# A change to a kernel

A Trainium2 kernel in Tile for eight cores. Each change is traced through the code before it is run; then its result is given, and at the end why.

## The inputs

From the reference program:

~~~python
kernel_name = 'mk_conv_seq_d1_conv_nhwc512_d904c1'
_drawn_inputs = setup_float32
def setup_float32(seed: int = 0):
    np.random.seed(seed)
    _w = jnp.asarray
    def _rec_inputs():
        import jax
        import jax.numpy as jnp
        _gk = jax.random.key(0)
        x = 7.22e-05 + 1 * jax.random.normal(jax.random.fold_in(_gk, 1), (16, 32, 32, 512), jnp.float32)
        return x
    x = _rec_inputs()
    def _L0_conv_setup():
        import jax, jax.numpy as jnp
        import numpy as np
        N_HEADS = 8
        GROUPS = 32
        EPS = 1e-06
        def _group_norm(x, scale, bias):
            B, T, C = x.shape
            xg = x.reshape(B, T, GROUPS, C // GROUPS)
            mean = xg.mean(axis=(1, 3), keepdims=True)
            var = xg.var(axis=(1, 3), keepdims=True)
            xg = (xg - mean) * jax.lax.rsqrt(var + EPS)
            return xg.reshape(B, T, C) * scale + bias
        def _qkv_attention(qkv):
            bs, length, width = qkv.shape
            ch = width // (3 * N_HEADS)
            q, k, v = jnp.split(qkv, 3, axis=-1)
            scale = 1.0 / np.sqrt(np.sqrt(ch))
            q = (q * scale).reshape(bs * N_HEADS, length, ch)
            k = (k * scale).reshape(bs * N_HEADS, length, ch)
            v = v.reshape(bs * N_HEADS, length, ch)
            weight = jnp.einsum('btc,bsc->bts', q, k)
            weight = jax.nn.softmax(weight.astype(jnp.float32), axis=-1).astype(qkv.dtype)
            a = jnp.einsum('bts,bsc->btc', weight, v)
            return a.reshape(bs, length, -1)
        key = jax.random.key(0)
        ks = jax.random.split(key, 4)
        B, H, W, C = (16, 32, 32, 512)
        x = jax.random.normal(ks[0], (B, H, W, C), dtype=jnp.float32)
        norm_scale = jnp.ones((C,), dtype=jnp.float32)
        norm_bias = jnp.zeros((C,), dtype=jnp.float32)
        qkv_w = jax.random.normal(ks[1], (C, 3 * C), dtype=jnp.float32) / np.sqrt(C)
        qkv_b = jax.random.normal(ks[2], (3 * C,), dtype=jnp.float32) * 0.02
        proj_w = jax.random.normal(ks[3], (C, C), dtype=jnp.float32) / np.sqrt(C)
        proj_b = jnp.zeros((C,), dtype=jnp.float32)
        return {'x': x, 'norm_scale': norm_scale, 'norm_bias': norm_bias, 'qkv_w': qkv_w, 'qkv_b': qkv_b, 'proj_w': proj_w, 'proj_b': proj_b}
    _L0_conv_all = _L0_conv_setup()
    _L0_conv_in = {k: v for k, v in _L0_conv_all.items() if k in ('norm_scale', 'norm_bias', 'qkv_w', 'qkv_b', 'proj_w', 'proj_b', )}
    del _L0_conv_all
    return {
        "x": x,
        "L0_conv_norm_scale": _L0_conv_in["norm_scale"],
        "L0_conv_norm_bias": _L0_conv_in["norm_bias"],
        "L0_conv_qkv_w": _L0_conv_in["qkv_w"],
        "L0_conv_qkv_b": _L0_conv_in["qkv_b"],
        "L0_conv_proj_w": _L0_conv_in["proj_w"],
        "L0_conv_proj_b": _L0_conv_in["proj_b"],
    }
def setup_float32(seed=0):
    import zlib
    import numpy as np
    out = dict(_drawn_inputs(seed))
    spreads = {'L0_conv_norm_scale': (1.0, 0.6),
     'L0_conv_norm_bias': (0.0, 0.1),
     'L0_conv_proj_b': (0.0, 0.1)}
    factors = {'L0_conv_qkv_b': 8.0}
    for name, (base, spread) in spreads.items():
        noise = np.random.default_rng([zlib.crc32(name.encode()), seed]).standard_normal(out[name].shape)
        drawn = base * np.exp(spread * noise) if base else spread * noise
        out[name] = jnp.asarray(drawn.astype(out[name].dtype))
    for name, factor in factors.items():
        out[name] = (out[name] * factor).astype(out[name].dtype)
    return out
def setup_inputs():
    return {k: jnp.asarray(v).astype(jnp.bfloat16) for k, v in setup_float32(0).items()}
~~~

## The kernel

This version passes the check below.

~~~python
import contextlib
import concourse.bass as bass
from concourse import mybir
from concourse.kernels.custom_comms.operand import get_peer_info
from concourse.libnrt import PhysicalAddress, ArmIdentity
BF = mybir.dt.bfloat16
F32 = mybir.dt.float32
ALU = mybir.AluOpType
ACTF = mybir.ActivationFunctionType
ENG = mybir.EngineType
Z_MIN, Z_MAX = 1e-20, 1e20
NH = 16
GP = 3
VW = 66
def input_shard_spec():
    return {"x": (("core_a", "core_b", "hbm"), None, None, None)}
def kernel(tc, ins, outs):
    nc = tc.nc
    x = ins["x"].rearrange("b h w c -> (b h w) c")
    out = outs[0].rearrange("b h w c -> (b h w) c")
    gam, bet = ins["L0_conv_norm_scale"], ins["L0_conv_norm_bias"]
    qkv_w, qkv_b = ins["L0_conv_qkv_w"], ins["L0_conv_qkv_b"]
    proj_w, proj_b = ins["L0_conv_proj_w"], ins["L0_conv_proj_b"]
    stage = nc.dram_tensor("stage", [8, NH - 1, 128, 512], BF)
    stage_l = nc.dram_tensor("stage_l", [8, 2, 128, 256], BF)
    with tc.sbuf_pool(name="const", bufs=1) as cp, \
         contextlib.ExitStack() as ps_stack:
        wp = ps_stack.enter_context(tc.sbuf_pool(name="work", bufs=3))
        psS = ps_stack.enter_context(tc.psum_pool(name="psS", bufs=3))
        psF = ps_stack.enter_context(tc.psum_pool(name="psF", bufs=2))
        x_sb = [cp.tile([128, 4, 512], BF, name=f"x{i}") for i in range(4)]
        xb_all = cp.tile([128, NH, 512], BF, name="xb_all")
        xb = [xb_all[:, h] for h in range(NH)]
        wq = cp.tile([128, 4, 1536], BF, name="wq")
        wpj = cp.tile([128, 4, 512], BF, name="wpj")
        prow = cp.tile([16, 128], BF, name="prow")
        prm = cp.tile([128, 16], F32, name="prm")
        mhalf = cp.tile([128, 4], F32, name="mhalf")
        ident = cp.tile([128, 128], BF, name="ident")
        ones = cp.tile([128, 2], BF, name="ones")
        junk = cp.tile([128, 2], F32, name="junk")
        warm = cp.tile([128, 512], BF, name="warm")
        gavg = [cp.tile([128, 128], F32, name=f"gavg{b}") for b in range(2)]
        vb = cp.tile([128, 512], BF, name="vb")
        pb = cp.tile([128, 512], BF, name="pb")
        xT = [cp.tile([128, 4, 1024], BF, name=f"xT{b}") for b in range(2)]
        q_all = cp.tile([128, NH, 8, 128], BF, name="q_all")
        qd = [q_all[:, h] for h in range(NH)]
        k_all = cp.tile([128, NH, 4, 128], BF, name="k_all")
        kT = [k_all[:, h] for h in range(NH)]
        v_all = cp.tile([128, NH, 8, VW], BF, name="v_all")
        v = [v_all[:, h] for h in range(NH)]
        o = [cp.tile([128, 512], BF, name=f"o{h}") for h in range(NH - 1)]
        o_l = [cp.tile([128, 256], BF, name=f"ol{c}") for c in range(2)]
        rz = cp.tile([128, 2 * NH, 4], F32, name="rz")
        mv = [cp.tile([128, 4, 2], F32, name=f"mv{b}") for b in range(2)]
        ab = [cp.tile([128, 2, 4], F32, name=f"ab{b}") for b in range(2)]
        zok = cp.tile([128, 8 * NH], F32, name="zok")
        zcnt = cp.tile([128, 1], F32, name="zcnt")
        onesf = cp.tile([128, 128], F32, name="onesf")
        mine = cp.tile([16, 16], F32, name="mine")
        every = cp.tile([16, 8, 16], F32, name="every")
        flag = cp.tile([1, 1], F32, name="flag")
        flag_i = cp.tile([1, 1], mybir.dt.int32, name="flag_i")
        st1 = cp.tile([128, 4, 4, 6], F32, name="st1")
        xr = x.rearrange("(g t p) c -> g p t c", t=2, p=128)
        def load_x(eng, i):
            eng.dma_start(out=x_sb[i // 2][:, 2 * (i % 2):2 * (i % 2) + 2, :], in_=xr[i])
        wr = qkv_w.rearrange("(k p) n -> p k n", p=128)
        load_x(nc.sync, 0)
        load_x(nc.scalar, 1)
        nc.scalar.dma_start(out=prow[0:4, :], in_=gam.rearrange("(k p) -> k p", p=128))
        nc.scalar.dma_start(out=prow[4:8, :], in_=bet.rearrange("(k p) -> k p", p=128))
        nc.scalar.dma_start(out=prow[8:16, :], in_=qkv_b[0:1024].rearrange("(k p) -> k p", p=128))
        load_x(nc.sync, 2)
        load_x(nc.sync, 3)
        nc.sync.dma_start(out=wq[:, :, 0:512], in_=wr[:, :, 0:512])
        nc.sync.dma_start(out=wq[:, :, 512:1024], in_=wr[:, :, 512:1024])
        nc.sync.dma_start(out=wq[:, :, 1024:1536], in_=wr[:, :, 1024:1536])
        nc.sync.dma_start(out=vb[:], in_=qkv_b[1024:1536].partition_broadcast(128))
        nc.sync.dma_start(out=pb[:], in_=proj_b[:].partition_broadcast(128))
        nc.sync.dma_start(out=wpj[:], in_=proj_w.rearrange("(k p) n -> p k n", p=128))
        for i in range(4, 8):
            load_x(nc.sync, i)
        CY = 1.0 / 1.95
        class Clock:
            pe, act, dve = 0.0, 0.0, 0.0
            f_free = [0.0, 0.0]
            f_next = 0
            s_free = [0.0, 0.0, 0.0]
            s_next = 0
            rows = 128
        ck = Clock()
        def pe_run(cost, rows, after):
            ck.pe = max(ck.pe, after)
            if rows != ck.rows:
                ck.pe += 109
                ck.rows = rows
            ck.pe += cost
        def f_at():
            return ck.f_free[ck.f_next]
        def f_begin(after=0.0):
            ck.pe = max(ck.pe, after, f_at())
        def pe_step(cost):
            pe_run(cost, 128, 0.0)
        def f_end(dve_cost):
            ck.dve = max(ck.dve, ck.pe + 200) + dve_cost
            ck.f_free[ck.f_next] = ck.dve + 150
            ck.f_next ^= 1
            return ck.dve + 150
        def f_tile(shape, dt):
            return psF.tile(shape, dt, name="F", tag="F")
        def transpose_part(i):
            f_begin()
            ps = f_tile([128, 4, 128], BF)
            for k in range(4):
                nc.tensor.transpose(ps[:, k, :], x_sb[2 + i // 4][:, i % 4, k * 128:(k + 1) * 128], ident[:])
            pe_step(512 * CY)
            nc.vector.tensor_copy(xT[1][:, :, i * 128:(i + 1) * 128], ps[:])
            f_end(340)
            yield 263
        def stat_part(i):
            for k in range(2 * (i % 2), 2 * (i % 2) + 2):
                nc.vector.bn_stats(st1[:, k, i // 2, :], xT[1][:, k, (i // 2) * 256:(i // 2) * 256 + 256])
            ck.dve = max(ck.dve, ck.pe) + 660
            yield 20
        def var_of(mean, e2, var):
            nc.scalar.activation(var, mean, ACTF.Square)
            nc.vector.scalar_tensor_tensor(var, e2, 1e-6, var, ALU.add, ALU.subtract)
            nc.vector.tensor_scalar(var, var, 1e-6, None, ALU.max)
        def scale_offset(b, mg, rs):
            nc.vector.tensor_tensor(ab[b][:, 0, :], rs, prm[:, 0:4], ALU.mult)
            nc.vector.tensor_tensor(mg, mg, rs, ALU.mult)
            nc.vector.tensor_tensor(ab[b][:, 1, :], prm[:, 4:8], mg, ALU.subtract)
        def stat_end():
            for k in range(4):
                nc.vector.bn_aggr(mv[1][:, k, :], st1[:, k, :, :])
            m2 = wp.tile([128, 4], F32, name="m2")
            nc.vector.tensor_tensor(m2[:], mv[1][:, :, 0], mv[1][:, :, 0], ALU.mult)
            nc.vector.tensor_tensor(mv[1][:, :, 1], mv[1][:, :, 1], m2[:], ALU.add)
            ck.dve = max(ck.dve, ck.pe) + 1200
            stat_done.append(ck.dve + 200)
            yield 20
        stat_done = []
        def chain1():
            f_begin(stat_done[0])
            gp = f_tile([128, 4, 2], F32)
            nc.tensor.matmul(gp[:], gavg[1][:], mv[1][:], start=True, stop=True)
            gs = cp.tile([128, 4, 2], F32, name="gs1")
            mg = cp.tile([128, 4], F32, name="mg1")
            var = cp.tile([128, 4], F32, name="var1")
            nc.vector.tensor_copy(gs[:], gp[:])
            nc.vector.tensor_tensor(var[:], gs[:, :, 0], gs[:, :, 0], ALU.mult)
            nc.vector.scalar_tensor_tensor(var[:], gs[:, :, 1], 1e-6, var[:], ALU.add, ALU.subtract)
            nc.vector.tensor_scalar(var[:], var[:], 1e-6, None, ALU.max)
            nc.gpsimd.tensor_tensor(var[:], var[:], mhalf[:], ALU.pow)
            nc.vector.tensor_tensor(mg[:], gs[:, :, 0], prm[:, 0:4], ALU.mult)
            late.extend([mg, var])
            pe_step(300)
            f_end(700)
            ck.dve += 1000
            yield 300
        late = []
        def chain1_end():
            scale_offset(1, late[0][:], late[1][:])
            ck.dve += 500
            yield 20
        def normalise(b, k, t0, t1):
            nc.vector.tensor_scalar(xT[b][:, k, t0:t1], xT[b][:, k, t0:t1], ab[b][:, 0, k:k + 1],
                                    ab[b][:, 1, k:k + 1], ALU.mult, ALU.add)
            ck.dve = max(ck.dve, ck.pe) + 160 + (t1 - t0) * 0.3
        def normalise1(k):
            normalise(1, k, 0, 1024)
            yield 20
        def qk_tile(which, h):
            b, t0 = h // 8, (h % 8) * 128
            f_begin()
            ps = f_tile([128, 4, 128], F32)
            for j in range(4):
                col = which * 512 + j * 128
                for k in range(4):
                    nc.tensor.matmul(ps[:, j, :], wq[:, k, col:col + 128], xT[b][:, k, t0:t0 + 128],
                                     start=(j == 0 and k == 0), stop=(j == 3 and k == 3), skip_group_check=True)
                pe_step(512 * CY)
                if j < 3:
                    yield 263
            bias = prm[:, 8 + which * 4:12 + which * 4].unsqueeze(2)
            if which == 1:
                f_end(605)
                for j0, j1 in ((0, 1), (1, 4)) if h == 0 else ((0, 4),):
                    nc.vector.tensor_tensor(kT[h][:, j0:j1, :], ps[:, j0:j1, :],
                                            bias[:, j0:j1].to_broadcast([128, j1 - j0, 128]), ALU.add)
            else:
                q5 = qd[h][:].rearrange("p (j r) t -> p j r t", r=2)
                nc.vector.tensor_tensor(q5[:, :, 0, :], ps[:], bias.to_broadcast([128, 4, 128]), ALU.add)
                f_end(605)
                for d, s in ((64, 0), (0, 64)):
                    nc.vector.tensor_copy(q5[d:d + 64, :, 1, :], q5[s:s + 64, :, 0, :])
                    ck.dve += 210
            qk_done[h] = ck.dve + 150
            yield 263
        def v_tile(h):
            b, t0 = h // 8, (h % 8) * 128
            f_begin()
            ps = f_tile([128, 512], F32)
            for k in range(4):
                nc.tensor.matmul(ps[:], xT[b][:, k, t0:t0 + 128], wq[:, k, 1024:1536], start=(k == 0), stop=(k == 3))
                pe_step(512 * CY)
                if k < 3:
                    yield 263
            nc.vector.tensor_tensor(v[h][:, :, 0:64], ps[:].rearrange("p (a c) -> p a c", c=64),
                                    vb[:].rearrange("p (a c) -> p a c", c=64), ALU.add)
            v_done[h] = f_end(605)
            yield 263
        pt, exp_done, qk_done, v_done, last = {}, {}, {}, {}, {}
        def s_pair(p):
            hh, j = p // 4, p % 4
            h, th = hh // 2, hh % 2
            ps = psS.tile([128, 2, 512], F32, name="S", tag="S")
            for r in range(2):
                nc.tensor.matmul(ps[:, r, :], kT[h][64 * r:64 * r + 64, j, :],
                                 qd[h][64 * r:64 * r + 64, 4 * th:4 * th + 4, :], start=True, stop=True)
            if j == 0:
                pt[hh] = wp.tile([128, 4, 2, 512], BF, name="pt", bufs=4)
            nc.scalar.activation(pt[hh][:, j, :, :], ps[:], ACTF.Exp, scale=0.125)
            pe_run(512 * CY, 64, ck.s_free[ck.s_next])
            ck.act = max(ck.act, ck.pe + 200) + 905
            exp_done[p] = ck.s_free[ck.s_next] = ck.act + 150
            ck.s_next = (ck.s_next + 1) % 3
        a_t, aT_t = {}, {}
        tr_ready, pj_ready = {}, {}
        def av_at(hh, j=3):
            return max(exp_done[4 * hh + j], f_at(), v_done[hh // 2])
        def av_mm(ps, hh, j):
            h = hh // 2
            for r in range(2):
                for tt in range(4):
                    c = (tt ^ r) * 128
                    nc.tensor.matmul(ps[:, tt, 0:65], pt[hh][:, j, r, c:c + 128], v[h][:, 2 * j + r, 0:65],
                                     start=(j == 0 and r == 0 and tt == 0), stop=(j == 3 and r == 1 and tt == 3),
                                     skip_group_check=True)
        def av_norm(ps, hh):
            h, th = hh // 2, hh % 2
            if th == 0:
                a_t[h] = wp.tile([128, 8, 64], BF, name="a")
            nc.vector.reciprocal(rz[:, hh, :].unsqueeze(2), ps[:, :, 64:65])
            nc.vector.tensor_tensor(a_t[h][:, 4 * th:4 * th + 4, :], ps[:, :, 0:64],
                                    rz[:, hh, :].unsqueeze(2).to_broadcast([128, 4, 64]), ALU.mult)
        def av_half(hh):
            f_begin(av_at(hh))
            ps = f_tile([128, 4, 128], F32)
            for j in range(4):
                av_mm(ps, hh, j)
                pe_step(8 * 33.4)
                if j < 3:
                    yield 0
            av_norm(ps, hh)
            done = f_end(555)
            if hh % 2:
                tr_ready[hh // 2] = done
            yield 0
        def last_tr(th, ps):
            av = a_t[NH - 1][:].rearrange("p a c -> p (a c)")
            for k in range(2):
                nc.tensor.transpose(ps[:, k, :], av[:, (2 * th + k) * 128:(2 * th + k + 1) * 128], ident[:])
            last[th] = wp.tile([128, 2, 128], BF, name=f"aTl{th}", bufs=1)
            nc.vector.tensor_copy(last[th][:], ps[:])
        def last_pj(th, c, ps):
            for k in range(2):
                nc.tensor.matmul(ps[:], last[th][:, k, :], wpj[:, 2 * th + k, c * 256:c * 256 + 256],
                                 start=(th == 0 and k == 0), stop=(th == 1 and k == 1))
        def finish_last():
            last_tr(0, f_tile([128, 2, 128], BF))
            av = f_tile([128, 4, 128], F32)
            av_mm(av, 2 * NH - 1, 0)
            av_mm(av, 2 * NH - 1, 1)
            pj = [psS.tile([128, 256], F32, name=f"pj{c}", tag="S") for c in range(2)]
            for c in range(2):
                last_pj(0, c, pj[c])
            av_mm(av, 2 * NH - 1, 2)
            av_mm(av, 2 * NH - 1, 3)
            av_norm(av, 2 * NH - 1)
            rzf = rz[:].rearrange("p a b -> p (a b)")
            nc.vector.tensor_scalar(zok[:], rzf, Z_MIN, None, ALU.is_ge)
            nc.vector.scalar_tensor_tensor(zok[:], rzf, Z_MAX, zok[:], ALU.is_le, ALU.mult, accum_out=zcnt[:])
            last_tr(1, psS.tile([128, 2, 128], BF, name="trl", tag="S"))
            for c in range(2):
                last_pj(1, c, pj[c])
                nc.vector.tensor_tensor(o_l[c][:], pj[c][:], xb[NH - 1][:, c * 256:c * 256 + 256], ALU.add)
            cnt = f_tile([128, 16], F32)
            nc.tensor.matmul(cnt[:], onesf[:], zcnt[:].to_broadcast([128, 16]), start=True, stop=True)
            nc.vector.tensor_scalar(mine[:], cnt[0:16, :], 128.0 * 8 * NH - 0.5, None, ALU.is_ge)
        def tr_tile(h):
            f_begin(tr_ready[h])
            ps = f_tile([128, 4, 128], BF)
            av = a_t.pop(h)[:].rearrange("p a c -> p (a c)")
            for k in range(4):
                nc.tensor.transpose(ps[:, k, :], av[:, k * 128:(k + 1) * 128], ident[:])
            aT_t[h] = wp.tile([128, 4, 128], BF, name="aT")
            nc.vector.tensor_copy(aT_t[h][:], ps[:])
            pe_step(512 * CY)
            pj_ready[h] = f_end(340)
            yield 263
        def pj_tile(h):
            f_begin(pj_ready[h])
            ps = f_tile([128, 512], F32)
            at = aT_t.pop(h)
            for k in range(4):
                nc.tensor.matmul(ps[:], at[:, k, :], wpj[:, k, :], start=(k == 0), stop=(k == 3))
                pe_step(512 * CY)
                if k < 3:
                    yield 263
            nc.vector.tensor_tensor(o[h][:], ps[:], xb[h][:], ALU.add)
            f_end(605)
            yield 263
        def xb_tile(h):
            nc.gpsimd.tensor_tensor(xb[h][:], x_sb[h // 4][:, h % 4, :], pb[:], ALU.add)
        with tc.manual_schedule(engines={ENG.PE, ENG.Activation, ENG.DVE, ENG.Pool}):
            nc.vector.memset(warm[:], 0.0)
            nc.vector.memset(ones[:], 1.0)
            nc.scalar.activation(junk[:, 0:1], ones[:, 0:1], ACTF.Sqrt)
            nc.gpsimd.memset(ident[:], 1.0)
            nc.gpsimd.affine_select(out=ident[:], in_=ident[:], compare_op=ALU.is_equal, fill=0.0, base=0,
                                    pattern=[[-1, 128]], channel_multiplier=1)
            for b, n in ((0, 16 * 1024.0), (1, 16.0)):
                nc.gpsimd.memset(gavg[b][:], 1.0 / n)
                g3 = gavg[b][:].rearrange("p (a c) -> p a c", c=16)
                nc.gpsimd.affine_select(out=g3, in_=g3, compare_op=ALU.is_ge, fill=0.0, base=0,
                                        pattern=[[-16, 8], [0, 16]], channel_multiplier=1)
                nc.gpsimd.affine_select(out=g3, in_=g3, compare_op=ALU.is_ge, fill=0.0, base=15,
                                        pattern=[[16, 8], [0, 16]], channel_multiplier=-1)
            nc.gpsimd.memset(mhalf[:], -0.5)
            for h in range(8):
                nc.gpsimd.memset(v[h][:, :, 64:66], 1.0)
            wps = psF.tile([128, 512], F32, name="wps", tag="F")
            for i in range(5):
                nc.tensor.matmul(wps[:], warm[:, 0:128], warm[:], start=True, stop=True)
            prow_ps = f_tile([128, 16], BF)
            gram = psS.tile([128, 2, 512], F32, name="gram", tag="S")
            def gram_part(tb):
                for k in range(4):
                    xk = x_sb[tb // 4][:, tb % 4, k * 128:(k + 1) * 128]
                    nc.tensor.matmul(gram[:, 0, k * 128:(k + 1) * 128], xk, xk, start=(tb == 0 and k == 0),
                                     stop=(tb == 7 and k == 3), skip_group_check=True)
                    nc.tensor.matmul(gram[:, 1, k:k + 1], xk, ones[:, 0:1], start=(tb == 0 and k == 0),
                                     stop=(tb == 7 and k == 3), skip_group_check=True)
            def tr_x0_mm(i, ps):
                for t in range(2):
                    for k in range(4):
                        nc.tensor.transpose(ps[:, k, t * 128:(t + 1) * 128],
                                            x_sb[i // 2][:, 2 * (i % 2) + t, k * 128:(k + 1) * 128], ident[:])
            def tr_x0_copy(i, ps):
                nc.scalar.copy(xT[0][:, :, i * 256:(i + 1) * 256], ps[:])
            def tr_x0(i, ps):
                tr_x0_mm(i, ps)
                tr_x0_copy(i, ps)
            for tb in range(8):
                gram_part(tb)
            tr_x0(0, psS.tile([128, 4, 256], BF, name="tp0", tag="S"))
            tps = [psS.tile([128, 4, 256], BF, name="tp1", tag="S")]
            nc.tensor.transpose(prow_ps[:], prow[:], ident[0:16, 0:16])
            for i in (2, 3):
                tps.append(f_tile([128, 4, 256], BF))
            for i in range(1, 4):
                tr_x0_mm(i, tps[i - 1])
            dscr = wp.tile([128, 4, 128], BF, name="dscr")
            for k in range(4):
                nc.vector.scalar_tensor_tensor(dscr[:, k, :], gram[:, 0, k * 128:(k + 1) * 128], 1.0, ident[:],
                                               ALU.mult, ALU.mult, accum_out=mv[0][:, k, 1:2])
            nc.vector.tensor_copy(mv[0][:, :, 0], gram[:, 1, 0:4])
            nc.vector.tensor_copy(prm[:], prow_ps[:])
            gp = psS.tile([128, 4, 2], F32, name="gp", tag="S")
            nc.tensor.matmul(gp[:], gavg[0][:], mv[0][:], start=True, stop=True)
            tr_x0_copy(2, tps[1])
            wps = psS.tile([128, 512], F32, name="wps2", tag="S")
            for i in range(5):
                nc.tensor.matmul(wps[:], warm[:, 0:128], warm[:], start=True, stop=True)
            mg = cp.tile([128, 4], F32, name="mg0")
            var = cp.tile([128, 4], F32, name="var0")
            var_of(gp[:, :, 0], gp[:, :, 1], var[:])
            nc.vector.tensor_tensor(mg[:], gp[:, :, 0], prm[:, 0:4], ALU.mult)
            nc.scalar.activation(var[:], var[:], ACTF.Sqrt)
            tr_x0_copy(3, tps[2])
            nc.vector.reciprocal(var[:], var[:])
            scale_offset(0, mg[:], var[:])
            for k in range(3):
                normalise(0, k, 0, 128)
            nc.scalar.activation(xT[0][:, 3, 0:128], xT[0][:, 3, 0:128], ACTF.Identity,
                                 bias=ab[0][:, 1, 3:4], scale=ab[0][:, 0, 3:4])
            tr_x0_copy(1, tps[0])
            nc.scalar.activation(junk[:, 1:2], ones[:, 0:1], ACTF.Exp)
            for w in range(2):
                for _ in qk_tile(w, 0):
                    pass
            for k in range(4):
                normalise(0, k, 128, 1024)
            for f in range(0, 3):
                xb_tile(f)
            ck.pe = ck.act = 0.0
            ck.dve = 2000.0
            ck.f_free = [0.0, 0.0]
            qk_done[0] = 0.0
            fill = []
            for i in range(8):
                fill.append((10 + 3 * i, 263, transpose_part, (i,)))
                if i % 2:
                    for z in (0, 1):
                        fill.append((11 + 3 * i + z, 20, stat_part, (i - 1 + z,)))
            fill.append((35, 20, stat_end, ()))
            fill.append((38, 300, chain1, ()))
            fill.append((40, 20, chain1_end, ()))
            for k in range(4):
                fill.append((41 + k, 20, normalise1, (k,)))
            for h in range(NH):
                if h:
                    fill.append((h * 8 - 3, 1050, qk_tile, (0, h)))
                    fill.append((h * 8 - 1, 1050, qk_tile, (1, h)))
                fill.append((h * 8 + 4, 1050, v_tile, (h,)))
                if h < NH - 1:
                    early = 3 if h == NH - 2 else 0
                    fill.append(((h + 1) * 8 + 3 - early, 263, tr_tile, (h,)))
                    fill.append(((h + 1) * 8 + 6 - early, 1050, pj_tile, (h,)))
            fill.sort(key=lambda f: f[0])
            fill_xb = list(range(3, NH))
            chain_fns = (transpose_part, stat_part, stat_end, chain1, chain1_end, normalise1)
            def ready(f):
                chain = [g for g in fill if g[2] in chain_fns]
                if chain and (f[2] in chain_fns and f is not chain[0] or f[2] in (qk_tile, v_tile) and f[3][-1] >= 8):
                    return 1e18
                if f[2] is chain1:
                    return stat_done[0] if stat_done else 1e18
                if f[2] is tr_tile:
                    return tr_ready.get(f[3][0], 1e18)
                if f[2] is pj_tile:
                    return pj_ready.get(f[3][0], 1e18)
                return 0.0
            credit, avq, hh_next, p0, job = 0.0, [], 0, 0, None
            while p0 < 128 or job or avq and avq[0] < 2 * NH - 1 or fill:
                force = [f for f in fill if f[2] is qk_tile and f[3][1] * 8 <= p0 + GP - 1]
                s_at = None
                if p0 < 128 and not force and len(avq) <= 2 and (p0 + GP - 1) // 8 in qk_done or p0 >= 126 and p0 < 128:
                    s_at = max(ck.s_free[(ck.s_next + i) % 3] - 263 * i for i in range(GP))
                    s_at = max(s_at, qk_done[min(127, p0 + GP - 1) // 8])
                if s_at is not None and s_at <= ck.pe + 20 and credit <= 0:
                    what = 'S'
                elif job:
                    what = 'J'
                else:
                    av = None
                    if avq and avq[0] < 2 * NH - 1:
                        need = [f for f in fill if f[2] is v_tile and f[3][0] == avq[0] // 2]
                        if need:
                            force = force or need
                        else:
                            av = av_at(avq[0])
                    chain = [f for f in fill if f[2] in chain_fns]
                    if force and chain and force[0][3][-1] >= 8:
                        force = chain
                    cand = None
                    for f in force[:1] or fill:
                        if f[2] in (stat_part, stat_end, chain1_end, normalise1):
                            at = max(ck.pe, ck.dve - 700, ready(f))
                        else:
                            at = max(f_at(), ready(f))
                        if at < 1e17 and (cand is None or at < cand[0] - 1):
                            cand = (at, f)
                            if at <= ck.pe:
                                break
                    opts = []
                    if av is not None:
                        opts.append((max(av, ck.pe + 20), 0, 'A'))
                    if cand:
                        opts.append((max(cand[0], ck.pe + 20), 1 if credit > 0 or force else 3, 'F'))
                    if s_at is not None:
                        opts.append((max(s_at, ck.pe + 20), 2, 'S'))
                    what = min(opts)[2]
                    if what == 'A':
                        job = av_half(avq.pop(0))
                    elif what == 'F':
                        fill.remove(cand[1])
                        job = cand[1][2](*cand[1][3])
                if what != 'S':
                    cost = next(job, None)
                    if cost is None:
                        job = None
                    else:
                        credit -= cost
                    continue
                for p in range(p0, min(128, p0 + GP)):
                    s_pair(p)
                if fill_xb:
                    xb_tile(fill_xb.pop(0))
                if p0 == 3:
                    for h in range(8, NH):
                        nc.gpsimd.memset(v[h][:, :, 64:66], 1.0)
                    nc.gpsimd.memset(onesf[:], 1.0)
                p0 += GP
                credit, cum = 0.0, 0.0
                for f in fill:
                    cum += f[1]
                    credit = max(credit, cum / max(1, (f[0] - p0) // GP + 1))
                credit = max(credit, cum / max(1, (128 - p0) / GP + 1))
                while 4 * hh_next + 3 < min(p0, 128):
                    avq.append(hh_next)
                    hh_next += 1
            finish_last()
            ps_stack.close()
        group = [list(range(8))]
        outr = out.rearrange("(r h p) c -> r h p c", r=8, p=128)
        with tc.collective(replica_groups=group, shared_outs=[stage[:], stage_l[:], every[:]], sems=NH + 2) as cc:
            for arm in tc.SwitchCoreId(engines=[ENG.Pool, ENG.SP]):
                rank, base, inc, peer = _route(arm)
                if rank == 0:
                    cc.wait_entry_barrier(synchronizes=[stage[:], stage_l[:], every[:]])
                    for h in range(NH - 1):
                        nc.sync.dma_start(out=out[h * 128:(h + 1) * 128, :], in_=o[h][:])
                        cc.wait_inc(cc.sems[h], inc, acquire=[stage[:, h]])
                        nc.sync.dma_start(out=outr[1:8, h], in_=stage[1:8, h])
                    for c in range(2):
                        cols = slice(c * 256, c * 256 + 256)
                        nc.sync.dma_start(out=outr[0, NH - 1][:, cols], in_=o_l[c][:])
                        cc.wait_inc(cc.sems[NH - 1 + c], inc, acquire=[stage_l[:, c]])
                        nc.sync.dma_start(out=outr[1:8, NH - 1][:, :, cols], in_=stage_l[1:8, c])
                else:
                    for i in range(NH + 1):
                        dst, src = (stage[rank, i], o[i]) if i < NH - 1 else (stage_l[rank, i - NH + 1], o_l[i - NH + 1])
                        cc.remote_dma(dst, src[:], remote_sem=cc.sems[i], pid=peer.peer_pid,
                                      routing_id=peer.peer_routing_id, dma_engine_mask=peer.peer_dma_mask)
            cc.remote_dma_broadcast_einops(every[:], mine[:], remote_sem=cc.sems[NH + 1], repeat="R p f -> S p R f")
            cc.wait_inc(cc.sems[NH + 1], 16, acquire=[every[:]])
        nc.vector.tensor_reduce(flag[:], every[0:1, :, :], mybir.AxisListType.XY, ALU.min)
        nc.vector.tensor_copy(flag_i[:], flag[:])
        good = nc.values_load(flag_i[0:1, 0:1], min_val=0, max_val=1)
        with tc.If(good == 0, preferred_fallthrough_block=False):
            stage_f = nc.dram_tensor("stage_f", [8, NH, 128, 512], BF)
            with tc.sbuf_pool(name="safe", bufs=2) as sp, \
                 tc.psum_pool(name="safe_s", bufs=1) as fps, \
                 tc.psum_pool(name="safe_t", bufs=1) as fpt:
                o_f = sp.tile([128, NH, 512], BF, name="of", bufs=1)
                with tc.For_i(0, NH, 1) as h:
                    one = bass.ds(h, 1)
                    qh = sp.tile([128, 1, 8, 128], BF, name="fq")
                    kh = sp.tile([128, 1, 512], BF, name="fk")
                    vh = sp.tile([128, 1, 8, VW], BF, name="fv")
                    nc.scalar.copy(qh[:], q_all[:, one])
                    nc.scalar.copy(kh[:], k_all[:, one].rearrange("p h j s -> p h (j s)"))
                    nc.scalar.copy(vh[:], v_all[:, one])
                    a = sp.tile([128, 8, 64], BF, name="fa")
                    for t in range(8):
                        sc = fps.tile([128, 2, 512], F32, name="fsc")
                        for r in range(2):
                            half = slice(64 * r, 64 * r + 64)
                            nc.tensor.matmul(sc[:, r, :], qh[half, 0, t ^ r, :], kh[half, 0, :], start=True, stop=True)
                        mx = sp.tile([128, 1], F32, name="fmx")
                        nc.vector.tensor_reduce(mx[:], sc[:], mybir.AxisListType.XY, ALU.max)
                        nc.vector.tensor_scalar(mx[:], mx[:], -0.125, None, ALU.mult)
                        pr = sp.tile([128, 2, 4, 128], BF, name="fpr")
                        z = sp.tile([128, 1], F32, name="fz")
                        nc.scalar.activation(pr[:].rearrange("p r j s -> p r (j s)"), sc[:], ACTF.Exp, bias=mx[:],
                                             scale=0.125, accum_out=z[:])
                        pps = fpt.tile([128, 8, 128], BF, name="fpps")
                        for i in range(8):
                            nc.tensor.transpose(pps[:, i, :], pr[:, i // 4, i % 4, :], ident[:])
                        pT = sp.tile([128, 8, 128], BF, name="fpT")
                        nc.vector.tensor_copy(pT[:], pps[:])
                        aps = fpt.tile([128, 64], F32, name="faps")
                        for i in range(8):
                            nc.tensor.matmul(aps[:], pT[:, i, :], vh[:, 0, 2 * (i % 4) + i // 4, 0:64], start=(i == 0),
                                             stop=(i == 7))
                        nc.vector.reciprocal(z[:], z[:])
                        nc.vector.tensor_scalar(a[:, t, :], aps[:], z[:, 0:1], None, ALU.mult)
                    tps = fpt.tile([128, 4, 128], BF, name="ftps")
                    for k in range(4):
                        nc.tensor.transpose(tps[:, k, :], a[:, 2 * k:2 * k + 2, :].rearrange("p a c -> p (a c)"), ident[:])
                    aT = sp.tile([128, 4, 128], BF, name="faT")
                    nc.vector.tensor_copy(aT[:], tps[:])
                    ops = fpt.tile([128, 512], F32, name="fops")
                    for k in range(4):
                        nc.tensor.matmul(ops[:], aT[:, k, :], wpj[:, k, :], start=(k == 0), stop=(k == 3))
                    nc.vector.tensor_tensor(o_f[:, one, :], ops[:].unsqueeze(1), xb_all[:, one, :], ALU.add)
                with tc.collective(replica_groups=group, shared_outs=[stage_f[:]], sems=1, stream="safe") as cc:
                    for arm in tc.SwitchCoreId(engines=[ENG.Pool, ENG.SP]):
                        rank, base, inc, peer = _route(arm)
                        if rank == 0:
                            cc.wait_entry_barrier(synchronizes=[stage_f[:]])
                            nc.sync.dma_start(out=outr[0].rearrange("h p c -> p h c"), in_=o_f[:])
                            cc.wait_inc(cc.sems[0], inc, acquire=[stage_f[:]])
                            nc.sync.dma_start(out=outr[1:8], in_=stage_f[1:8])
                        else:
                            cc.remote_dma(stage_f[rank].rearrange("h p c -> p h c"), o_f[:], remote_sem=cc.sems[0], pid=peer.peer_pid,
                                          routing_id=peer.peer_routing_id, dma_engine_mask=peer.peer_dma_mask)
def _route(arm):
    rank = arm.logical % 8
    base = arm.logical - rank
    inc = sum(bin(get_peer_info(_pa(base + r), arm.pa).peer_dma_mask).count("1") for r in range(1, 8)) if rank == 0 else 0
    return rank, base, inc, get_peer_info(arm.pa, _pa(base)) if rank else None
def _pa(logical):
    for k in range(128):
        a = ArmIdentity(k, n=128)
        if a.logical == logical:
            return a.pa
    raise KeyError(logical)
~~~

## The check

Each version is built for the chip and then run in the instruction-level simulator with its race detector on. The run must end, and the outputs must be finite and agree with the reference within bounds. A version can fail by a data race, a semaphore race, a deadlock, NaN or inf, wrong values, a read of memory that it has not written, or a refusal by the build. The simulator fills memory that was never written with NaN and refuses most reads of bytes that still belong to an earlier tile. Tile gives a tile its slot at its first write; tiles of one tag take their slots in the order in which the code first writes them, while other ready work may be reordered; a deadlock over slots is found when the kernel is built.

## Change 1, to the kernel above

~~~diff
--- before.py
+++ after.py
@@ -507,11 +507,14 @@
             ps_stack.close()
         group = [list(range(8))]
         outr = out.rearrange("(r h p) c -> r h p c", r=8, p=128)
+        def tell_all(cc):
+            cc.remote_dma_broadcast_einops(every[:], mine[:], remote_sem=cc.sems[NH + 1], repeat="R p f -> S p R f")
         with tc.collective(replica_groups=group, shared_outs=[stage[:], stage_l[:], every[:]], sems=NH + 2) as cc:
             for arm in tc.SwitchCoreId(engines=[ENG.Pool, ENG.SP]):
                 rank, base, inc, peer = _route(arm)
                 if rank == 0:
                     cc.wait_entry_barrier(synchronizes=[stage[:], stage_l[:], every[:]])
+                    tell_all(cc)
                     for h in range(NH - 1):
                         nc.sync.dma_start(out=out[h * 128:(h + 1) * 128, :], in_=o[h][:])
                         cc.wait_inc(cc.sems[h], inc, acquire=[stage[:, h]])
@@ -526,7 +529,6 @@
                         dst, src = (stage[rank, i], o[i]) if i < NH - 1 else (stage_l[rank, i - NH + 1], o_l[i - NH + 1])
                         cc.remote_dma(dst, src[:], remote_sem=cc.sems[i], pid=peer.peer_pid,
                                       routing_id=peer.peer_routing_id, dma_engine_mask=peer.peer_dma_mask)
-            cc.remote_dma_broadcast_einops(every[:], mine[:], remote_sem=cc.sems[NH + 1], repeat="R p f -> S p R f")
             cc.wait_inc(cc.sems[NH + 1], 16, acquire=[every[:]])
         nc.vector.tensor_reduce(flag[:], every[0:1, :, :], mybir.AxisListType.XY, ALU.min)
         nc.vector.tensor_copy(flag_i[:], flag[:])
@@ -539,36 +541,40 @@
                 o_f = sp.tile([128, NH, 512], BF, name="of", bufs=1)
                 with tc.For_i(0, NH, 1) as h:
                     one = bass.ds(h, 1)
-                    qh = sp.tile([128, 1, 8, 128], BF, name="fq")
                     kh = sp.tile([128, 1, 512], BF, name="fk")
                     vh = sp.tile([128, 1, 8, VW], BF, name="fv")
-                    nc.scalar.copy(qh[:], q_all[:, one])
+                    qh = sp.tile([128, 1, 1024], BF, name="fq")
                     nc.scalar.copy(kh[:], k_all[:, one].rearrange("p h j s -> p h (j s)"))
                     nc.scalar.copy(vh[:], v_all[:, one])
+                    nc.scalar.copy(qh[:], q_all[:, one].rearrange("p h b t -> p h (b t)"))
                     a = sp.tile([128, 8, 64], BF, name="fa")
-                    for t in range(8):
-                        sc = fps.tile([128, 2, 512], F32, name="fsc")
-                        for r in range(2):
-                            half = slice(64 * r, 64 * r + 64)
-                            nc.tensor.matmul(sc[:, r, :], qh[half, 0, t ^ r, :], kh[half, 0, :], start=True, stop=True)
-                        mx = sp.tile([128, 1], F32, name="fmx")
-                        nc.vector.tensor_reduce(mx[:], sc[:], mybir.AxisListType.XY, ALU.max)
-                        nc.vector.tensor_scalar(mx[:], mx[:], -0.125, None, ALU.mult)
-                        pr = sp.tile([128, 2, 4, 128], BF, name="fpr")
-                        z = sp.tile([128, 1], F32, name="fz")
-                        nc.scalar.activation(pr[:].rearrange("p r j s -> p r (j s)"), sc[:], ACTF.Exp, bias=mx[:],
-                                             scale=0.125, accum_out=z[:])
-                        pps = fpt.tile([128, 8, 128], BF, name="fpps")
-                        for i in range(8):
-                            nc.tensor.transpose(pps[:, i, :], pr[:, i // 4, i % 4, :], ident[:])
-                        pT = sp.tile([128, 8, 128], BF, name="fpT")
-                        nc.vector.tensor_copy(pT[:], pps[:])
-                        aps = fpt.tile([128, 64], F32, name="faps")
-                        for i in range(8):
-                            nc.tensor.matmul(aps[:], pT[:, i, :], vh[:, 0, 2 * (i % 4) + i // 4, 0:64], start=(i == 0),
-                                             stop=(i == 7))
-                        nc.vector.reciprocal(z[:], z[:])
-                        nc.vector.tensor_scalar(a[:, t, :], aps[:], z[:, 0:1], None, ALU.mult)
+                    with tc.For_i(0, 4, 1) as t2:
+                        q2 = sp.tile([128, 1, 2, 128], BF, name="fq2")
+                        nc.scalar.copy(q2[:], qh[:, 0, :].rearrange("p (u b t) -> p u b t", u=4, b=2)[:, bass.ds(t2, 1)])
+                        for t in range(2):
+                            sc = fps.tile([128, 2, 512], F32, name="fsc")
+                            for r in range(2):
+                                half = slice(64 * r, 64 * r + 64)
+                                nc.tensor.matmul(sc[:, r, :], q2[half, 0, t ^ r, :], kh[half, 0, :], start=True, stop=True)
+                            mx = sp.tile([128, 1], F32, name="fmx")
+                            nc.vector.tensor_reduce(mx[:], sc[:], mybir.AxisListType.XY, ALU.max)
+                            nc.vector.tensor_scalar(mx[:], mx[:], -0.125, None, ALU.mult)
+                            pr = sp.tile([128, 2, 4, 128], BF, name="fpr")
+                            z = sp.tile([128, 1], F32, name="fz")
+                            nc.scalar.activation(pr[:].rearrange("p r j s -> p r (j s)"), sc[:], ACTF.Exp, bias=mx[:],
+                                                 scale=0.125, accum_out=z[:])
+                            pps = fpt.tile([128, 8, 128], BF, name="fpps")
+                            for i in range(8):
+                                nc.tensor.transpose(pps[:, i, :], pr[:, i // 4, i % 4, :], ident[:])
+                            pT = sp.tile([128, 8, 128], BF, name="fpT")
+                            nc.vector.tensor_copy(pT[:], pps[:])
+                            aps = fpt.tile([128, 64], F32, name="faps")
+                            for i in range(8):
+                                nc.tensor.matmul(aps[:], pT[:, i, :], vh[:, 0, 2 * (i % 4) + i // 4, 0:64], start=(i == 0),
+                                                 stop=(i == 7))
+                            nc.vector.reciprocal(z[:], z[:])
+                            nc.vector.tensor_scalar(a[:].rearrange("p (u b) c -> p u b c", b=2)[:, bass.ds(t2, 1), t, :],
+                                                    aps[:].unsqueeze(1), z[:, 0:1], None, ALU.mult)
                     tps = fpt.tile([128, 4, 128], BF, name="ftps")
                     for k in range(4):
                         nc.tensor.transpose(tps[:, k, :], a[:, 2 * k:2 * k + 2, :].rearrange("p a c -> p (a c)"), ident[:])
~~~

### Trace

1. The diff, hunk by hunk.
 - Hunk 1a: defines `tell_all(cc)`, which holds the `cc.remote_dma_broadcast_einops(every[:], mine[:], remote_sem=cc.sems[NH + 1], ...)` call. It touches `mine` [16, 16] F32, `every` [16, 8, 16] F32 and semaphore index 17.
 - Hunk 1b: calls `tell_all(cc)` under `if rank == 0:`, after `cc.wait_entry_barrier(...)`.
 - Hunk 2: removes the broadcast that stood after the `for arm` loop. `cc.wait_inc(cc.sems[NH + 1], 16, acquire=[every[:]])` stays there.
 - Hunk 3a: in the fallback, `qh` becomes [128, 1, 1024] and is copied after `kh` and `vh`.
 - Hunk 3b: the Python loop over eight `t` becomes `tc.For_i(0, 4, 1) as t2` with two static `t`; new tag `fq2`, [128, 1, 2, 128] BF; the write of `a` gets a runtime index.

2. Who runs `tell_all`? The enclosing lines are `for arm in tc.SwitchCoreId(engines=[ENG.Pool, ENG.SP]):`, `rank, base, inc, peer = _route(arm)` and `if rank == 0:`. `_route` computes `rank = arm.logical % 8`. The loop writes one arm per core identity, and a core executes its own arm.
 For an arm with logical 0, rank is 0 and the arm holds the entry barrier, then the broadcast, then the output copies. For an arm with logical 3, rank is 3 and the `else` branch runs: `for i in range(NH + 1)` gives 17 `cc.remote_dma` calls on `cc.sems[0]` to `cc.sems[16]`. For an arm with logical 7, the 17 calls are the same.
 No `else` arm names `cc.sems[17]` or `mine`. So cores 1 to 7 issue no broadcast; in the earlier version the call was outside the switch and all eight cores issued it.

3. Does the wait on `cc.sems[17]` need all eight senders? The wait is `cc.wait_inc(cc.sems[NH + 1], 16, acquire=[every[:]])`, outside the switch, so every core executes it.
 The pattern `R p f -> S p R f` puts the sender index R into the middle dimension of `every`, which has size 8. One sender fills `every[:, R, :]`, 16 elements per partition, of 8 × 16 = 128. The acquire covers all of `every`, and the reader is `nc.vector.tensor_reduce(flag[:], every[0:1, :, :], ..., ALU.min)`, which reads all eight slots.
 In the passing version the wait of 16 therefore has to stand for all eight arrivals at each core. Were one sender worth 16, the wait would be met with seven slots unwritten, and the old kernel would have been refused for a read of unwritten memory or raced. Eight senders sharing 16 gives 2 per sender. The exact share is inside the helper, but any equal positive share summing to 16 gives the same conclusion.

4. Semaphore values after the change. At core 0: its own broadcast delivers about 2 to `cc.sems[17]`; cores 1 to 7 deliver 0. At core 3: 2 from core 0, 0 from the rest. At core 7: the same. The total is 2 against 16 on all eight cores.
 Is there another incrementer of index 17? The other remote semaphores are `cc.sems[i]` with i from 0 to 16, and the local waits in the rank 0 arm name `cc.sems[h]` for h 0 to 14 and `cc.sems[NH - 1 + c]` for 15 and 16. None reaches 17. The Trainium skill's page on debugging hangs lists an unsatisfiable semaphore wait as a kernel-level cause of a hang, and this wait is one: no later instruction of any core can raise the count, because what follows the wait depends on it.

5. Could the helper itself contain a switch over cores, so that the call inside one arm still covers all? The helper's body is left out. Whatever branches it writes lie inside the rank 0 arm, so cores 1 to 7 jump past them. A helper that refuses to be called in an arm would be met at build; no printed line shows such a refusal, and `cc.remote_dma` is itself called inside arms. The possibility stays small but open.

6. Does moving the call earlier in core 0 cause a fault of its own? `mine` is written by `nc.vector.tensor_scalar(mine[:], cnt[0:16, :], ...)` in `finish_last()`, traced before the collective, so its writer precedes the read. The call stands after the entry barrier naming `every[:]`. No data hazard is visible here; the missing senders remain the fault.

7. Is the rest of the main exchange intact? `cc.sems[0]` to `cc.sems[16]` still get the seven peers' transfers, and `inc` sums the same mask bits. Core 0 can finish its 17 waits, then stops at the wait of index 17. All eight cores stop there, before `flag`, `flag_i` and the `tc.If`.

8. Fallback, `qh`. `q_all[:, one]` is [128, 1, 8, 128]; `"p h b t -> p h (b t)"` gives [128, 1, 1024], contiguous, equal to the new `qh`. The view `"p (u b t) -> p u b t"` with u=4, b=2 has t=128, and `[:, bass.ds(t2, 1)]` is [128, 1, 2, 128], the shape of `q2`. This closes.

9. Fallback, block indices. The old matmul used block `t ^ r` for t from 0 to 7. With t = 2·t2 + t', XOR by r in {0, 1} changes only the low bit, so the block is 2·t2 + (t' ^ r). At t2=0: blocks 0, 1 and 1, 0. At t2=2, t'=1, r=1: 5 ^ 1 = 4, and `q2` index 0 is block 4. At t2=3, t'=1, r=0: block 7. All equal the old ones.
 `q2[half, 0, t ^ r, :]` and `kh[half, 0, :]` both use partitions 0–63 or 64–127, so the contraction halves match.

10. Fallback, the write of `a`. `a` [128, 8, 64] viewed as [128, 4, 2, 64] and indexed `[:, bass.ds(t2, 1), t, :]` is [128, 1, 64], matching `aps[:].unsqueeze(1)`. Over four trips, rows 0 to 7 are each written once before the transposes read `a`. The output is SBUF bf16 from VectorE with one PSUM input, which is legal. The scalar `z[:, 0:1]` is per partition as before.
 PSUM in the fallback: `fsc` takes 2 banks, and `fpps`, `faps`, `ftps`, `fops` one each, 6 of 8, unchanged. `fq2` adds 512 bytes × 2 buffers, small.

11. Weighing. The fallback rewrite closes in shapes, indices and banks, and it is not reached in any case. The certain fault is in the main collective: seven of eight senders were dropped while every core still waits for the full 16 on `cc.sems[NH + 1]`. It does not depend on schedule or data. No wrong value can come first, because `every` is not read until the wait is met. A refusal by the helper at build is the remaining alternative, with no printed line behind it. The forecast is that the run stops, with all cores waiting on semaphore index 17.

Verdict before the run: it deadlocks (chance of passing: 3 in 100).

### Result

The version deadlocked.

~~~text
concourse.bass_interp.DeadlockException: Deadlock detected!
 Core 2 deadlocked waiting for Sem121 (DVE_88), sem=246 is_ge 248 in instruction I-14091
 Core 2 deadlocked waiting for Sem121 (DVE_88), sem=246 is_ge 248 in instruction I-14088
~~~

## Trying a fix

Steps 2 to 4 found it. Core 2's Sem121 stands at 246 of 248, likely because `tensor_reduce` into `flag` waits on `every` and `tensor_copy` into `flag_i` follows it. Index 17 gets 2 of 16. Each `else` arm must call `tell_all(cc)` too, keeping core 0's early call.

~~~diff
--- before.py
+++ after.py
@@ -530,4 +530,5 @@
                         cc.remote_dma(dst, src[:], remote_sem=cc.sems[i], pid=peer.peer_pid,
                                       routing_id=peer.peer_routing_id, dma_engine_mask=peer.peer_dma_mask)
+                    tell_all(cc)
             cc.wait_inc(cc.sems[NH + 1], 16, acquire=[every[:]])
         nc.vector.tensor_reduce(flag[:], every[0:1, :, :], mybir.AxisListType.XY, ALU.min)
~~~

All eight cores now send once, so each core's `cc.sems[NH + 1]` gains 8 × 2 = 16 and every slot of `every` is filled. In ranks 1 to 7 the call follows the 17 sends, the order of the passing version. The risk is the helper's bookkeeping when the call stands in every arm, since only the arms with rank 0 were built so. The rewritten fallback was built already and closes in shapes; it weighs little. Chance of passing: 83 in 100.

The patched version passed the check.

The pass confirms that one `tell_all(cc)` in each arm supplies the missing counts, and that the build takes the call in every arm; the patched version was not run on a chip. It cures the fault and keeps core 0's early call. Cores 1 to 7 still send after their 17 transfers. One call after the arm loop would also serve, but gives up core 0's early place. The fallback is not proven by this run.

## Why change 1 failed

The deciding rule is a settled fact about the tools: in a `repeat=` push into an SBUF tile, as `every` is here, each sender adds 2 to every receiver, so the announced 16 needs all eight senders. As called here, `cc.wait_inc` itself holds no engine; it makes this core's later reads and writes of `every` wait. Before the change the broadcast stood outside the switch over cores, so every core sent. After it only core 0 sent, so each core's semaphore could reach only 2 of 16.

A chip would hang too by the code, since the increments are never issued; not run.

The trace in hindsight. The forecast was right. Steps 2 and 4 decided it.

Step 3 is false in "so every core executes it": as called here, `cc.wait_inc` only declares the count and executes nothing. Step 7 is false in "then stops at the wait of index 17. All eight cores stop there, before `flag`": what is held is the first reader of `every`, the `tensor_reduce` that writes `flag`.

Step 5 rested on the helper's left-out body. The deadlock in the simulator settles that the build did not refuse the call in the rank 0 arm, and the pass of the patched version settles it for the other arms. The share of 2, left partly open in step 3, is a settled fact. The fallback traced in steps 8 to 10 is reached only when `good` is 0, and no result shown bears on its values.

To carry over. When a broadcast that pushes (`repeat=` or `rearrange=`) is moved into arms of a switch over cores, multiply the senders that remain by what each adds to a receiver, 2 here, and compare it with the announced count. If it falls short, find the first later read or write of the acquired buffer, since that cannot go ahead, as here; even with none, the end of the kernel still waits for the announced count.
